# A change to a kernel

A Trainium2 kernel in raw Bass. Each change is traced through the code before it is run; then its result is given, and at the end why.

## The inputs

The reference program's inputs, by name, type and shape:

~~~text
x: float32 [6250, 128]
src: int32 [200000]
dst: int32 [200000]
edge_type_2: int32 [200000]
edge_type_64: int32 [200000]
edge_weight: float32 [200000]
L0_gnn_W_self: float32 [128, 128]
L0_gnn_b_self: float32 [128]
L0_gnn_W_msg: float32 [128, 128]
L0_gnn_b_msg: float32 [128]
L0_gnn_rel_emb: float32 [64, 128]
L1_gnn_W0: float32 [128, 128]
L1_gnn_b0: float32 [128]
L1_gnn_W1: float32 [128, 128]
L1_gnn_b1: float32 [128]
L1_gnn_attention: float32 [2, 4, 32]
L1_gnn_scale: float32 [2, 4, 32]
L1_gnn_offset: float32 [2, 4, 32]
L2_gnn_W_data: float32 [128, 128]
L2_gnn_b_data: float32 [128]
L2_gnn_W_control: float32 [128, 128]
L2_gnn_b_control: float32 [128]
L2_gnn_W_self: float32 [128, 128]
L2_gnn_b_self: float32 [128]
L3_gnn_W: float32 [128, 128]
L3_gnn_b: float32 [128]
~~~

## The kernel

This version passes the check below. Parts that the changes do not touch are left out, as marked.

~~~python
import concourse.bass as bass
from concourse import mybir
from contextlib import ExitStack
P = 128
ALU = mybir.AluOpType
ACT = mybir.ActivationFunctionType
AX = mybir.AxisListType
F32 = mybir.dt.float32
F32R = mybir.dt.float32r
BF16 = mybir.dt.bfloat16
I32 = mybir.dt.int32
U32 = mybir.dt.uint32
U8 = mybir.dt.uint8
RMAX = bass.bass_isa.ReduceOp.max
QUAD = 4
GROUP = 16
PAIR = 4
HEADS = 4
XW = 132
REC = 16
F_W = 1
H_DL, H_SL = 0, 4
B_REL, B_TYPE, B_TS, B_TD = 12, 13, 14, 15
NTE = 50
def gnn_four_layers_kernel(nc, t, out):
    N, D = t["x"].shape
    E = t["src"].shape[0]
    REL = t["L0_gnn_rel_emb"].shape[0]
    RSHIFT = 19
    RECIP = -(-(1 << RSHIFT) // (-(-N // P)))
    NT = -(-N // P)
    COLS = -(-(-(-E // P)) // (2 * GROUP)) * 2 * GROUP
# ... lines 33 to 35 left out
    BUCKETS = NT * NT
    NOV = -(-(SLOTS // P) // (2 * PAIR)) * 2 * PAIR
    NREC = BUCKETS + NOV
    assert D == P and N <= PAD and NT < 64 and COLS % PADS == 0 and REL <= 64
# ... lines 40 to 43 left out
    with ExitStack() as ctx:
        def sb(name, shape, dt, c=ctx):
            return c.enter_context(nc.sbuf_tensor(name, shape, dt))
        def sem(name, c=ctx):
            return c.enter_context(nc.semaphore(name))
        def ps(name, shape, c, dt=F32):
            return c.enter_context(nc.psum_tensor(name, shape, dt))
# ... lines 51 to 54 left out
        def twice(ap, n):
            return ap.unsqueeze(2).broadcast_to([P, n, 2])
        def equal(v, o, pairs, n, w, at=0):
            return v.tensor_tensor(o.rearrange("p n (a b) -> p n a b", b=2),
                                   iota_b[:, at:at + w].rearrange("p (a b) -> p a b", b=2).unsqueeze(1).broadcast_to([P, n, w // 2, 2]),
                                   pairs.unsqueeze(2).broadcast_to([P, n, w // 2, 2]), ALU.is_equal)
        def equal_both(v, o, pairs, n, w):
            return v.tensor_tensor(o.rearrange("p n k (a b) -> p (n k) a b", b=2),
                                   iota_b[:, 0:w].rearrange("p (a b) -> p a b", b=2).unsqueeze(1).broadcast_to([P, 2 * n, w // 2, 2]),
                                   pairs.unsqueeze(2).broadcast_to([P, 2 * n, w // 2, 2]), ALU.is_equal)
# ... lines 65 to 70 left out
        iota_b = sb("iota_b", [P, 2 * P], BF16)
        ident_f = sb("ident_f", [P, P], F32)
        eps = sb("eps", [P, 2], F32)
        deg_out = sb("deg_out", [P, NT], F32)
        one_b = sb("one_b", [P, 1], BF16)
        n_over = sb("n_over", [1, 1], I32)
        relx = sb("relx", [P, 3, P], BF16)
        relw = sb("relw", [REL, P + 1], F32)
        B = sb("B", [P, NT, P], F32)
        terms_at = nc.sbuf_base
        SUMS_BYTES = -(-NT * XW * 4 // 32) * 32
        ROW = 2 * P + 2
        terms = sb("terms", [P, (SUMS_BYTES + NT * ROW * 4) // 2], BF16)
        X = terms[:, 0:NT * 3 * P].rearrange("p (t s d) -> p t s d", s=3, d=P)
        early = terms[:, NT * 3 * P:NT * 6 * P]
        A1 = terms[:, 0:NT * XW * 2].bitcast(F32).rearrange("p (t w) -> p t w", w=XW)
        Xr = nc.alloc_sbuf_tensor_at("Xr", [P, NT, ROW], F32R, offset=terms_at + SUMS_BYTES)
        deg_in = sb("deg_in", [P, NT], F32)
        with ExitStack() as c1:
            zero_b = sb("zero_b", [P, P], BF16, c1)
            ident_b = sb("ident_b", [P, P], BF16, c1)
            ones_f = sb("ones_f", [P, P], F32, c1)
            earlier = sb("earlier", [P, QUAD, P], F32, c1)
            before = earlier[:, QUAD - 1, :]
            after = sb("after", [P, P], F32, c1)
            td_b = sb("td_b", [P, COLS + GROUP], BF16, c1)
            tiles_p = sb("tiles_p", [P, COLS + GROUP, 2, 2], BF16, c1)
            ts_p, td_p = tiles_p[:, :, 0, :], tiles_p[:, :, 1, :]
            ts64_b = sb("ts64_b", [P, COLS + GROUP], BF16, c1)
            own = sb("own", [P, COLS], F32, c1)
            bucket = sb("bucket", [NT, NT], F32, c1)
            key = sb("key", [P, COLS + GROUP], F32, c1)
            rec = early[:, 0:(COLS + GROUP) * REC // 2].bitcast(F32).rearrange("p (c w) -> p c w", w=REC // 4)
            null = sb("null", [P, 8 * GROUP, REC // 4], F32, c1)
            run = sb("run", [NT, 2, 2, NT], F32, c1)
            rec_h = rec[:, :, :].bitcast(BF16)
            rec_8 = rec[:, :, :].bitcast(U8)
# ... lines 108 to 114 stand in the diff
            prep = sem("prep", c1)
            null_ok = sem("null_ok", c1)
            nulled = sem("nulled", c1)
            c0 = ExitStack()
            psrc = sb("psrc", [P, COLS], I32, c0)
            pdst = sb("pdst", [P, COLS], I32, c0)
            esrc = sb("esrc", [P, COLS], I32, c0)
            edst = sb("edst", [P, COLS], I32, c0)
# ... lines 123 to 129 stand in the diff
                    for a, b in by_sixteens(full):
                        eng.dma_start(tl[a:b, :], t[name][a * COLS:b * COLS].rearrange("(p c) -> p c", c=COLS)).then_inc(done, 16)
                    if rest:
                        eng.dma_start(tl[full:full + 1, 0:rest], t[name][full * COLS:E].rearrange("(p c) -> p c", p=1)).then_inc(done, 16)
                LOAD = 16 * (len(by_sixteens(full)) + (1 if rest else 0))
# ... lines 135 to 148 stand in the diff
                    n = 0
                    for a in range(0, NREC, step):
                        b = min(a + step, NREC)
                        sp.dma_start(r[:, a * W:b * W], null[:, 0:b - a, :].rearrange("p c w -> p (c w)")).then_inc(nulled, 16)
                        n += 16
                @block.gpsimd
                def _(gp):
                    gp.iota(esrc[:, :].rearrange("p (a b) -> p a b", b=PADS), pattern=[[0, COLS // PADS], [1, PADS]],
                            base=PAD, channel_multiplier=0).then_inc(pads, 1)
                    gp.iota(edst[:, :].rearrange("p (a b) -> p a b", a=PADS), pattern=[[1, PADS], [0, COLS // PADS]],
                            base=PAD, channel_multiplier=0).then_inc(pads, 1)
                    gp.iota(iota_f[:, :], pattern=[[1, P]], base=0, channel_multiplier=0,
                            allow_small_or_imprecise_dtypes=True).then_inc(consts, 1)
                    gp.iota(iota_b[:, :], pattern=[[1, 2 * P]], base=0, channel_multiplier=0,
                            allow_small_or_imprecise_dtypes=True).then_inc(consts, 1)
                    gp.iota(bucket[:, :], pattern=[[1, NT]], base=0, channel_multiplier=NT,
                            allow_small_or_imprecise_dtypes=True).then_inc(consts, 1)
                    for m, v in ((ident_f, 0.0), (ident_b, 0.0), (earlier.rearrange("p k n -> p (k n)"), 1.0), (after, 1.0)):
                        gp.memset(m[:, :], v).then_inc(pool_step, 1)
                    gp.memset(ones_f[:, :], 1.0).then_inc(consts, 1)
                    gp.memset(zero_b[:, :], 0.0).then_inc(consts, 1)
                    gp.memset(one_b[:, :], 1.0).then_inc(consts, 1)
                    gp.memset(eps[:, 0:1], 1e-5).then_inc(consts, 1)
                    gp.memset(eps[:, 1:2], 1e-9).then_inc(consts, 1)
                    gp.wait_ge(pool_step, 4)
                    for m in (ident_f, ident_b):
                        gp.affine_select(out=m[:, :], in_=m[:, :], compare_op=ALU.not_equal, fill=1.0,
                                         base=0, pattern=[[-1, P]], channel_multiplier=1).then_inc(consts, 1)
                    gp.affine_select(out=before, in_=before, compare_op=ALU.is_gt, fill=0.0,
# ... lines 178 to 183 stand in the diff
                    def link(ins):
                        n[0] += 1
                        ins.then_inc(prep, 1)
                        v.wait_ge(prep, n[0])
                    v.memset(ety2[:, :], 0).then_inc(pads, 1)
                    v.memset(ety64[:, :], 0).then_inc(pads, 1)
                    v.memset(ew[:, :], 0.0).then_inc(pads, 1)
                    link(v.memset(null[:, :, :], 0.0))
                    v.memset(null_h[:, :, H_DL:H_DL + 2], -1.0).then_inc(null_ok, 1)
                    v.memset(null_h[:, :, H_SL:H_SL + 2], -1.0).then_inc(null_ok, 1)
                    for a in (td_b, ts64_b, key):
                        link(v.memset(a[:, COLS:COLS + GROUP], 0.0))
# ... lines 196 to 283 stand in the diff
                htd = sb("htd2", [P, 2, GROUP, NTE + P], BF16, c2)
                dego = sb("dego", [NT, P], F32, c2)
                degs = sb("degs", [P, NT], F32, c2)
                s_deg = sem("s_deg", c2)
                hT = sb("hT", [NT, 2, QUAD, P], F32, c2)
                junk = sb("junk", [P, 2, QUAD, QUAD * P], F32, c2)
                prod = sb("prod", [P, GROUP, 2, NT], F32, c2)
                rank = sb("rank", [P, 2, GROUP], F32, c2)
                base = sb("base", [P, GROUP, 2], F32, c2)
                far = sb("far", [P, GROUP], F32, c2)
                pos = sb("pos", [P, GROUP], I32, c2)
                posl = sb("posl", [P, GROUP], I32, c2)
                posh = sb("posh", [P, GROUP], I32, c2)
                idx = sb("idx", [P, COLS], U32, c2)
                pK = [ps(f"pK{i}", [P, 512], c2) for i in range(2)]
                pT = [ps(f"pT{i}", [P, 512], c2) for i in range(2)]
                pG = [ps(f"pG{i}", [P, 512], c2) for i in range(2)]
                pR = ps("pR", [P, 512], c2)
                DEPTH = 2
                HALF = GROUP // 2
                s_hot = sem("s_hot", c2)
                s_turned = sem("s_turned", c2)
                s_ht = sem("s_ht", c2)
                s_run = sem("s_run", c2)
                s_look = sem("s_look", c2)
                s_rank = sem("s_rank", c2)
                s_base = sem("s_base", c2)
                s_pos = sem("s_pos", c2)
                s_idx = sem("s_idx", c2)
                s_sent = [sem(f"s_sent{i}", c2) for i in range(2)]
                WT = sb("WT0", [P, 2, P], F32, c2)
                wnat = sb("wnat0", [P, 3, P], F32, c2)
                relT = sb("relT0", [P, REL], F32, c2)
                rel_r = sb("rel_r0", [REL, P], F32, c2)
                bias = sb("bias0", [P, 2, P], F32, c2)
                xT = sb("xT0", [P, 2, QUAD, P], F32, c2)
                msg = junk[:, 0, 0, :].rearrange("p (n d) -> p n d", d=P)
# ... lines 321 to 333 left out
                with nc.Block() as block:
                    @block.vector
                    def _(v):
                        v.sem_inc(s_rank, DEPTH)
                        v.sem_inc(s_base, DEPTH)
                        def hot(g, par):
                            cols = bass.ds(g * GROUP, GROUP)
                            equal(v, hts[:, par, :, :], ts_p[:, cols, :], GROUP, NTE)
                            equal(v, htd[:, par, :, 0:NTE], td_p[:, cols, :], GROUP, NTE)
                            ins = equal(v, htd[:, par, :, NTE:NTE + P], rec_h[:, cols, H_SL:H_SL + 2], GROUP, P)
                            ins.then_inc(s_hot, 1)
                        def places(g, par, hf):
                            h = 2 * g + hf
                            mine = slice(hf * HALF, (hf + 1) * HALF)
                            cols = bass.ds(g * GROUP + hf * HALF, HALF)
# ... lines 349 to 353 left out
                            v.scalar_tensor_tensor(out=far[:, mine], in0=base[:, mine, 0], scalar=float(P), in1=base[:, mine, 1],
                                                   op0=ALU.is_ge, op1=ALU.mult).then_inc(s_pos, 1)
# ... lines 356 to 358 left out
                            v.tensor_tensor(pos[:, mine], far[:, mine], own[:, cols], ALU.add).then_inc(s_pos, 1)
                            v.wait_ge(s_pos, h * 8 + 5)
                            v.tensor_scalar(posl[:, mine], pos[:, mine], P - 1, None, ALU.bitwise_and).then_inc(s_pos, 1)
                            v.tensor_scalar(posh[:, mine], pos[:, mine], 7, None, ALU.logical_shift_right).then_inc(s_pos, 1)
                            v.wait_ge(s_pos, h * 8 + 7)
                            v.scalar_tensor_tensor(out=idx[:, cols], in0=posl[:, mine], scalar=float(NREC), in1=posh[:, mine],
                                                   op0=ALU.mult, op1=ALU.add).then_inc(s_idx, 1)
                            v.sem_inc(s_pos, 1)
                        hot(0, 0)
                        with v.Fori(0, NG2) as i:
                            for par in range(2):
                                g = 2 * i + par
                                for w in range(GROUP // QUAD):
                                    q = g * (GROUP // QUAD) + w
                                    v.wait_ge(s_turned, q + 1)
                                    for k in range(QUAD):
                                        col = w * QUAD + k
                                        ins = v.scalar_tensor_tensor(out=junk[:, w % 2, k, 0:(k + 1) * P], in0=pK[w % 2][:, 0:(k + 1) * P], scalar=key[:, bass.ds(g * GROUP + col, 1)],
                                                                     in1=earlier[:, QUAD - 1 - k:QUAD, :].rearrange("p k n -> p (k n)"), op0=ALU.is_equal, op1=ALU.mult, accum_out=rank[:, par, col:col + 1])
                                    ins.then_inc(s_rank, 1)
                                    v.wait_ge(s_look, q + 3)
                                    v.tensor_tensor(prod[:, w * QUAD:(w + 1) * QUAD, :, :], pG[w % 2][:, 0:QUAD * 2 * NT].rearrange("p (k a b) -> p k a b", k=QUAD, a=2),
                                                    htd[:, par, w * QUAD:(w + 1) * QUAD, 0:NT].unsqueeze(2).broadcast_to([P, QUAD, 2, NT]), ALU.mult).then_inc(s_base, 1)
                                    if w % 2 == 1:
                                        places(g, par, w // 2)
                                    if w == 1:
                                        hot(g + 1, 1 - par)
                        v.wait_ge(s_deg, 1)
                        v.tensor_copy(dego[:, :], pR[0:NT, NTE:NTE + P]).then_inc(s_deg, 1)
# ... lines 388 to 392 left out
                        def link(ins):
                            n[0] += 1
                            ins.then_inc(s_link, 1)
                            v.wait_ge(s_link, n[0])
                        link(v.memset(relx[:, :, :], 0.0))
                        v.memset(relw[:, P:P + 1], 1.0)
                        v.wait_ge(s_wt, 4)
                        link(v.tensor_copy(relw[:, 0:P], pK[1][0:REL, 0:P]))
                        link(v.tensor_copy(relx[0:REL, 0, :], pK[1][0:REL, 0:P]))
                        link(v.tensor_tensor(rel_r[:, :], pK[1][0:REL, 0:P], relx[0:REL, 0, :], ALU.subtract))
                        link(v.tensor_copy(relx[0:REL, 1, :], rel_r[:, :]))
                        link(v.tensor_tensor(relx[0:REL, 2, :], rel_r[:, :], relx[0:REL, 1, :], ALU.subtract))
                        for j, (a, b) in enumerate(PARTS):
# ... lines 406 to 408 left out
                            wide = [bias[:, w, :].unsqueeze(1).broadcast_to([P, b - a, P]) for w in range(2)]
# ... lines 410 to 419 left out
                    def _(pe):
                        pe.sem_inc(s_look, DEPTH)
                        pe.matmul(pR[0:NT, 0:2 * P], zero_b[:, 0:NT], iota_b[:, :], start=True, stop=False, skip_group_check=True)
                        def keys_and_turn(q, w, par, g):
# ... lines 424 to 429 left out
                            for k in range(QUAD):
                                mm = pe.matmul(pT[w % 2][0:NT, k * P:(k + 1) * P], hts[:, par, w * QUAD + k, 0:NT], ident_b[:, :], start=True, stop=True)
                            mm.then_inc(s_turned, 1)
                        pe.wait_ge(s_hot, 1)
                        keys_and_turn(0, 0, 0, 0)
                        with pe.Fori(0, NG2) as i:
                            for par in range(2):
                                g = 2 * i + par
                                for w in range(GROUP // QUAD):
# ... lines 439 to 449 left out
                                    for k in range(QUAD):
                                        mm = pe.matmul(pG[w % 2][:, k * 2 * NT:(k + 1) * 2 * NT], hT[:, w % 2, k, :], run[:, w % 2, :, :].rearrange("p a b -> p (a b)"), start=True, stop=True)
                                    mm.then_inc(s_look, 1)
                        pe.matmul(pR[0:NT, 0:2 * P], zero_b[:, 0:NT], iota_b[:, :], start=False, stop=True, skip_group_check=True).then_inc(s_deg, 1)
# ... lines 454 to 460 left out
                        pe.transpose(pK[0][:, 2 * P:2 * P + REL], wnat[0:REL, 2, :], ident_f[0:REL, 0:REL]).then_inc(s_wt, 1)
                        pe.wait_ge(s_wc, 2)
                        pe.matmul(pK[1][0:REL, 0:P], relT[:, :], WT[:, 0, :], start=True, stop=True).then_inc(s_wt, 1)
# ... lines 464 to 466 left out
                        def turn_x(j):
# ... lines 468 to 470 left out
                            for k in range(b - a):
                                mm = pe.transpose(pK[j % 2][:, k * P:(k + 1) * P], B[:, a + k, :], ident_f[:, :])
                            mm.then_inc(s_tp, 1)
                        turn_x(0)
                        for j, (a, b) in enumerate(PARTS):
# ... lines 476 to 480 left out
                            for w, p in enumerate((pT, pG)):
                                for k in range(b - a):
                                    mm = pe.matmul(p[j % 2][:, k * P:(k + 1) * P], xT[:, j % 2, k, :], WT[:, w, :], start=True, stop=True)
                            mm.then_inc(s_y, 1)
                    @block.scalar
                    def _(act):
                        act.sem_inc(s_ht, DEPTH)
                        with act.Fori(0, NG2) as i:
                            for par in range(2):
                                g = 2 * i + par
                                for w in range(GROUP // QUAD):
                                    q = g * (GROUP // QUAD) + w
                                    act.wait_ge(s_turned, q + 1)
                                    act.wait_ge(s_look, q + 1)
                                    act.activation(run[:, w % 2, 0, :], pR[0:NT, 0:NT], ACT.Copy).then_inc(s_run, 1)
                                    act.activation(hT[:, w % 2, :, :].rearrange("p k n -> p (k n)"), pT[w % 2][0:NT, 0:QUAD * P], ACT.Copy).then_inc(s_ht, 1)
                        act.wait_ge(s_deg, 4)
                        act.activation(degs[:, :], degs[:, :], ACT.Sqrt).then_inc(s_deg, 1)
                        act.wait_ge(s_wt, 3)
                        act.activation(WT[:, :, :].rearrange("p w n -> p (w n)"), pK[0][:, 0:2 * P], ACT.Copy).then_inc(s_wc, 1)
                        act.activation(relT[:, :], pK[0][:, 2 * P:2 * P + REL], ACT.Copy).then_inc(s_wc, 1)
                        for j, (a, b) in enumerate(PARTS):
                            act.wait_ge(s_tp, j + 1)
                            if j >= 2:
                                act.wait_ge(s_y, j - 1)
                            act.activation(xT[:, j % 2, 0:b - a, :].rearrange("p n d -> p (n d)"), pK[j % 2][:, 0:(b - a) * P], ACT.Copy).then_inc(s_xt, 1)
                    @block.sync
                    def _(sp):
                        for j, w in enumerate(("L0_gnn_W_msg", "L0_gnn_W_self")):
                            sp.dma_start(wnat[:, j, :], t[w]).then_inc(s_load, 16)
                        sp.dma_start(wnat[0:REL, 2, :], t["L0_gnn_rel_emb"]).then_inc(s_load, 16)
                        for j, w in enumerate(("L0_gnn_b_msg", "L0_gnn_b_self")):
                            sp.dma_start(bias[:, j, :], t[w].rearrange("(a n) -> a n", a=1).broadcast_to([P, P])).then_inc(s_load, 16)
                        last = P - 1
                        assert 0 < N - last * NT < NT
                        sp.wait_ge(s_pad, 1)
                        for a, b in by_sixteens(last):
                            sp.dma_start(B[a:b, :, :], t["x"][a * NT:b * NT, :].rearrange("(p t) d -> p t d", t=NT)).then_inc(s_load, 16)
                        sp.dma_start(B[last:P, 0:N - last * NT, :], t["x"][last * NT:N, :].rearrange("(p t) d -> p t d", p=P - last)).then_inc(s_load, 16)
                    @block.gpsimd
                    def _(gp):
                        gp.memset(B[96:P, N - (P - 1) * NT:NT, :], 0.0).then_inc(s_pad, 1)
                        gp.wait_ge(nulled, 16 * -(-NREC // (8 * GROUP)))
                        for g in range(4 * NG2):
                            gp.wait_ge(s_idx, g + 1)
                            for k in range(g * HALF, (g + 1) * HALF):
                                gp.indirect_dma_start(rec_d, bass.IndirectOffsetOnAxis(ap=idx[:, k:k + 1], axis=0), rec[:, k, :], None).then_inc(s_sent[g % 2], 16)
                        gp.wait_ge(s_sent[0], 2 * NG2 * 16 * HALF)
                        gp.wait_ge(s_sent[1], 2 * NG2 * 16 * HALF)
# ... lines 530 to 533 left out
        A = sb("A", [P, NT, XW], F32)
# ... lines 535 to 574 left out
        def aggregate_shared(mode, name, acc):
# ... lines 576 to 580 left out
            with ExitStack() as c:
# ... lines 582 to 597 left out
                with nc.Block() as block:
                    if mode == "relation":
                        @block.sync
                        def _(sp):
                            sp.wait_ge(s_block, 16)
                            sp.dma_start(recs[:, :, :], records[:, 0:RC, :]).then_inc(s_recs, 16)
                        @block.gpsimd
                        def _(gp):
                            gp.memset(acc[:, :, :], 0.0).then_inc(s_clear, 1)
                    @block.vector
                    def _(v):
# ... lines 609 to 626 left out
                        def hot(g, at, par):
                            v.wait_ge(s_c, g + 1)
                            these = bass.ds(at, PAIR)
                            if mode == "weighted":
                                v.tensor_tensor(h2[:, par, :, :], iota_f[:, :].unsqueeze(1).broadcast_to([P, PAIR, P]),
                                                over_h[:, these, H_DL].unsqueeze(2).broadcast_to([P, PAIR, P]), ALU.is_equal)
                                for k in range(PAIR):
                                    ins = v.tensor_scalar(h1[:, par, k, :], iota_f[:, 0:P], over_sl[:, bass.ds(at + k, 1)],
                                                          over[:, bass.ds(at + k, 1), F_W], ALU.is_equal, ALU.mult)
                            else:
# ... lines 637 to 641 left out
                                ins = equal(v, h1[:, par, :, 0:P], over_h[:, these, H_SL:H_SL + 2], PAIR, P)
# ... lines 643 to 648 left out
                        def add(o, j):
                            for par in range(2):
# ... lines 651 to 653 left out
                                for k in range(PAIR):
                                    v.wait_ge(s_acc, (g + 2) * PAIR + k)
                                    dst = acc[:, bass.ds(bs[k], 1), 0:width].rearrange("p a w -> p (a w)")
                                    ins = v.tensor_tensor(dst, dst, pO[par][:, k, 0:width], ALU.add)
                                    if mode == "typed":
                                        dst = A1[:, bass.ds(bs[k], 1), 0:P].rearrange("p a w -> p (a w)")
                                        v.tensor_tensor(dst, dst, pO[par][:, k, P:2 * P], ALU.add)
                                        number = A1[:, bass.ds(bs[k], 1), P]
                                        ins = v.tensor_tensor(number, number, pC[par][:, k, 0:1], ALU.add)
# ... lines 663 to 687 left out
                    def _(act):
# ... lines 689 to 715 left out
                    def _(pe):
                        pe.sem_inc(s_c, DEPTH)
                        pe.sem_inc(s_o, DEPTH)
                        def table(g, par):
# ... lines 720 to 723 left out
                            for k in range(PAIR):
                                if by_source:
                                    mm = pe.matmul(pC[par][:, k, 0:P], h1[:, par, k, 0:P], h2[:, par, k, :], start=True, stop=True)
                                    if mode == "relation":
                                        mm = pe.matmul(pC[par][:, k, P:2 * P], h3[:, par, k, :], h2[:, par, k, :], start=True, stop=True)
                                    else:
                                        mm = pe.matmul(pC[par][:, k, P:2 * P], h1[:, par, k, P:2 * P], h2[:, par, k, :], start=True, stop=True)
                                else:
                                    mm = pe.matmul(pC[par][:, k, :], h2[:, par, k, :], h1[:, par, k, :], start=True, stop=True)
                            mm.then_inc(s_c, 1)
                        count = pe.value_load(n_over[0:1, 0:1], min_val=0, max_val=NOV)
                        def block_of_chunks(o):
                            pe.wait_ge(s_codes, o * CONV + CONV)
                            apart(pe)
                            with pe.Fori(0, NJ) as j:
                                i = o * NJ + j
                                with pe.If(i * (2 * PAIR) < count):
                                    table(2 * i, 0)
                                    table(2 * i + 1, 1)
                                    for par in range(2):
# ... lines 744 to 747 left out
                                        for k in range(PAIR):
# ... lines 749 to 751 left out
                                            if mode == "weighted":
                                                mm = pe.matmul(o_k, Cs[:, par, k, :], A[:, bass.ds(As[k], 1), :].rearrange("p a w -> p (a w)"), start=True, stop=True)
                                            elif mode == "typed":
                                                for h in range(2):
                                                    for s in range(2):
                                                        mm = pe.matmul(pO[par][:, k, h * P:(h + 1) * P], Cs[:, par, k, h * P:(h + 1) * P],
# ... lines 758 to 777 left out
        def aggregate_own(mode, name, acc, k):
# ... lines 779 to 784 left out
            NHB = 4 if mode == "relation" else 2
            AHEAD = 3 if mode == "relation" else 2
            nW, nB, nV = len(WEIGHTS[k]), len(BIASES[k]), len(VECTORS[k])
            with ExitStack() as c:
# ... lines 789 to 819 left out
                WT = sb(f"nWT{name}", [P, nW, P], F32, c) if nW else None
# ... lines 821 to 856 left out
                SUMS = len(pO)
# ... lines 858 to 895 left out
                with nc.Block() as block:
# ... lines 897 to 937 left out
                        def _(gp):
                            if mode == "weighted":
                                for i in range(NT):
                                    w = recs[:, i * NT:(i + 1) * NT, F_W]
                                    if i >= 2:
                                        gp.wait_ge(s_hot, (i - 1) * NQ)
                                    gp.tensor_copy(wt[:, i % 2, :, 0, :], twice(w, NT)).then_inc(s_term, 1)
                                    gp.wait_ge(s_term, 3 * i + 1)
                                    if i >= 1:
                                        gp.wait_ge(s_wt, i)
                                    gp.tensor_tensor(wrest, w, wt[:, i % 2, :, 0, 0], ALU.subtract).then_inc(s_term, 1)
                                    gp.wait_ge(s_term, 3 * i + 2)
                                    gp.tensor_copy(wt[:, i % 2, :, 1, :], twice(wrest, NT)).then_inc(s_term, 1)
                                    gp.wait_ge(s_term, 3 * i + 3)
                                    gp.tensor_tensor(wt[:, i % 2, :, 2, :], twice(wrest, NT), wt[:, i % 2, :, 1, :], ALU.subtract).then_inc(s_wt, 1)
                            gp.wait_ge(s_o, NT * U + PRE)
                            gp.memset(A1 if k == 1 else A[:, :, :], 0.0).then_inc(s_wiped, 1)
                            if k == 2:
                                gp.wait_ge(s_step, (NB - 1) * STEPS[k] + 3)
                                gp.memset(A1, 0.0).then_inc(s_wiped, 1)
                            gp.wait_ge(s_wiped, 1 if k == 1 else 3)
# ... lines 959 to 1304 left out
                    def _(act):
# ... lines 1306 to 1396 left out
                        def batch(o, m):
                            for tl in range(G7):
                                i = o * G7 + tl
                                for u in range(U):
                                    n = cut[u + 1] - cut[u]
                                    if mode == "typed":
                                        G = i * U + u
# ... lines 1404 to 1445 left out
                    def _(pe):
                        pe.sem_inc(s_c, PRE)
                        pe.sem_inc(s_o, PRE)
                        def table(i, u):
                            G = i * U + u
# ... lines 1451 to 1598 left out
                    def _(v):
                        v.tensor_reduce(gm[:, 0, :], q.rearrange("p t h -> p h t"), AX.X, ALU.max).then_inc(s_gm, 1)
                        v.wait_ge(s_gp, 1)
                        v.tensor_tensor(q, q, gm[:, 1, :].unsqueeze(1).broadcast_to([P, NT, HEADS]), ALU.subtract).then_inc(s_e, 1)
                        v.wait_ge(s_ex, 1)
                        h = A[:, :, 0:P].rearrange("p t (h d) -> p t h d", h=HEADS)
                        v.tensor_tensor(h, h, q.unsqueeze(3).broadcast_to([P, NT, HEADS, DV]), ALU.mult).then_inc(s_e, 1)
                    @block.gpsimd
                    def _(gp):
                        gp.wait_ge(s_gm, 1)
                        gp.partition_all_reduce(gm[:, 1, :], gm[:, 0, :], P, RMAX).then_inc(s_gp, 1)
                    @block.scalar
                    def _(act):
                        act.wait_ge(s_e, 1)
                        act.activation(q, q, ACT.Exp).then_inc(s_ex, 1)
# ... lines 1614 to 1619 left out
                    def _(v):
                        v.tensor_scalar(high[:, :, :].bitcast(I32), A[:, T, 0:P].bitcast(I32), -(1 << 12), None, ALU.bitwise_and).then_inc(s_r, 1)
                        v.wait_ge(s_r, NB)
                        v.tensor_tensor(Xr[:, T, P:2 * P], A[:, T, 0:P], high[:, :, :], ALU.subtract).then_inc(s_x1, 1)
                    @block.scalar
                    def _(act):
                        act.wait_ge(s_r, NB)
                        act.activation(Xr[:, T, 0:P], high[:, :, :], ACT.Copy).then_inc(s_x0, 1)
# ... lines 1628 to 1657 left out
~~~

## The check

Each version is built for the chip and then run in the instruction-level simulator with its race detector on. The run must end, and the outputs must be finite and agree with the reference within bounds. A version can fail by a data race, a semaphore race, a deadlock, NaN or inf, wrong values, a read of memory that it has not written, or a refusal by the build. The simulator fills memory that was never written with NaN and refuses most reads of bytes that still belong to an earlier tile. The race detector takes semaphore waits and drains, with what follows from them, as order. Queue order serves between TensorE's matmuls and transposes, except in the row-tile case below; on another engine it does not order a compute instruction's write after an earlier compute instruction's read, whatever the distance. It also counts as data races, when nothing orders them, two engines on one PSUM bank and 32-partition quadrant, reads included; two matmuls from different row tiles of one tiling mode into one bank and quadrant; and two Pool instructions in which different Q7 cores both read or both write the same 16 partitions, the cores being counted from each operand's start partition. A wait on an engine's compute instruction covers its earlier compute instructions. Most reads of SBUF or PSUM bytes last written under another tensor's name are refused, padding included.

## Change 1, to the kernel above

~~~diff
--- before.py
+++ after.py
@@ -108,7 +108,8 @@
             null_h = null[:, :, :].bitcast(BF16)
             null_8 = null[:, :, :].bitcast(U8)
             loads = sem("loads", c1)
-            ends = sem("ends", c1)
+            ends = [sem(f"ends{i}", c1) for i in range(2)]
+            placed, tiled = sem("placed", c1), sem("tiled", c1)
             pads = sem("pads", c1)
             consts = sem("consts", c1)
             pool_step = sem("pool_step", c1)
@@ -123,7 +124,22 @@
             ety2 = sb("ety2", [P, COLS], I32, c0)
             ety64 = sb("ety64", [P, COLS], I32, c0)
             ew = sb("ew", [P, COLS], F32, c0)
+            pH = ps("pH", [NT, 512], c0)
+            pB = ps("pB", [P, 512], c0)
+            h_tiles = sb("h_tiles", [P, 2, GROUP, 2, NTE], BF16, c0)
+            hts, htd = h_tiles[:, :, :, 0, :], h_tiles[:, :, :, 1, :]
+            dst_f = sb("dst_f", [P, 2, COLS], F32, c0)
+            cnt = sb("cnt", [NT, NT], F32, c0)
+            cnti = sb("cnti", [NT, NT], I32, c0)
+            incl = sb("incl", [NT, NT], F32, c0)
+            hot = sem("hot", c0)
+            filled = sem("filled", c0)
+            counted = sem("counted", c0)
+            ostep = sem("ostep", c0)
+            tri_done = sem("tri_done", c0)
+            HN = COLS // (2 * GROUP)
             with nc.Block() as block:
+                PADDED = 7
                 full = E // COLS
                 rest = E - full * COLS
                 def load_edges(eng, tl, name, done):
@@ -135,14 +151,47 @@
                 @block.scalar
                 def _(act):
                     act.wait_ge(pads, 5)
+                    act.wait_ge(ends[0], LOAD)
+                    act.wait_ge(ends[1], LOAD)
                     for tl, name in ((ety2, "edge_type_2"), (ety64, "edge_type_64"), (ew, "edge_weight")):
                         load_edges(act, tl, name, loads)
+                    act.wait_ge(placed, 1)
+                    act.wait_ge(prep, PADDED)
+                    act.activation(ts_p[:, 0:COLS, :], twice(esrc[:, :], COLS), ACT.Copy).then_inc(tiled, 1)
+                    act.activation(key[:, 0:COLS], esrc[:, :], ACT.Copy, scale=64.0).then_inc(filled, 1)
+                    act.activation(own[:, :], esrc[:, :], ACT.Copy, scale=float(NT * P)).then_inc(filled, 1)
+                    act.activation(ts64_b[:, 0:COLS], esrc[:, :], ACT.Copy, scale=64.0).then_inc(filled, 1)
+                    act.wait_ge(placed, 2)
+                    act.activation(dst_f[:, 0, :], edst[:, :], ACT.Copy).then_inc(filled, 1)
+                    act.activation(dst_f[:, 1, :], edst[:, :], ACT.Copy, scale=float(P)).then_inc(filled, 1)
+                    act.activation(td_b[:, 0:COLS], edst[:, :], ACT.Copy)
+                    act.activation(rec_h[:, 0:COLS, H_SL:H_SL + 2], twice(psrc[:, :], COLS), ACT.Copy)
+                    act.activation(rec_h[:, 0:COLS, H_DL:H_DL + 2], twice(pdst[:, :], COLS), ACT.Copy)
+                    act.activation(rec_8[:, 0:COLS, B_TS], esrc[:, :], ACT.Copy)
+                    act.activation(rec_8[:, 0:COLS, B_TD], edst[:, :], ACT.Copy)
+                    act.wait_ge(loads, 3 * LOAD)
+                    act.activation(rec[:, 0:COLS, F_W], ew[:, :], ACT.Copy).then_inc(filled, 1)
+                @block.tensor
+                def _(pe):
+                    pe.matmul(pH[:, 0:NT], zero_b[:, 0:NT], zero_b[:, 0:NT], start=True, stop=False, skip_group_check=True).then_inc(counted, 2)
+                    with pe.Fori(0, HN) as i:
+                        for par in range(2):
+                            pe.wait_ge(hot, 2 * i + par + 1)
+                            for k in range(GROUP):
+                                mm = pe.matmul(pH[:, 0:NT], hts[:, par, k, 0:NT], htd[:, par, k, 0:NT], start=False, stop=False, skip_group_check=True)
+                            mm.then_inc(counted, 1)
+                    pe.matmul(pH[:, 0:NT], zero_b[:, 0:NT], zero_b[:, 0:NT], start=False, stop=True, skip_group_check=True).then_inc(counted, 1)
+                    pe.wait_ge(ostep, 5)
+                    pe.matmul(pB[0:NT, 0:1], after[0:NT, 0:NT], incl[:, NT - 1:NT], start=True, stop=True).then_inc(tri_done, 1)
+                    pe.matmul(pB[0:1, 8:9], incl[:, NT - 1:NT], ones_f[0:NT, 0:1], start=True, stop=True).then_inc(tri_done, 1)
                 @block.sync
                 def _(sp):
                     sp.wait_ge(pads, 5)
-                    for tl, name in ((esrc, "src"), (edst, "dst")):
-                        load_edges(sp, tl, name, ends)
+                    for tl, name, done in ((esrc, "src", ends[0]), (edst, "dst", ends[1])):
+                        load_edges(sp, tl, name, done)
                     sp.wait_ge(null_ok, 2)
+                    sp.wait_ge(ends[0], LOAD)
+                    sp.wait_ge(ends[1], LOAD)
                     r = rec_d.rearrange("(p c) w -> p (c w)", p=P)
                     W = REC // 4
                     step = 8 * GROUP
@@ -178,6 +227,13 @@
                                      base=0, pattern=[[-1, P]], channel_multiplier=1).then_inc(consts, 1)
                     gp.affine_select(out=after[:, :], in_=after[:, :], compare_op=ALU.is_gt, fill=0.0,
                                      base=0, pattern=[[1, P]], channel_multiplier=-1).then_inc(consts, 1)
+                    gp.wait_ge(filled, 5)
+                    gp.tensor_tensor(key[:, 0:COLS], key[:, 0:COLS], dst_f[:, 0, :], ALU.add)
+                    gp.tensor_tensor(own[:, :], own[:, :], dst_f[:, 1, :], ALU.add)
+                    gp.wait_ge(filled, 6)
+                    gp.wait_ge(loads, 3 * LOAD)
+                    gp.tensor_scalar(rec_8[:, 0:COLS, B_TYPE], ety2[:, :], 0.0, 1.0, ALU.is_equal, ALU.is_lt)
+                    gp.tensor_scalar(rec_8[:, 0:COLS, B_REL], ety64[:, :], 0.0, float(REL - 1), ALU.max, ALU.min)
                 @block.vector
                 def _(v):
                     n = [0]
@@ -196,88 +252,42 @@
                     for a in (ts_p, td_p):
                         link(v.memset(a[:, COLS:COLS + GROUP, :], 0.0))
                     link(v.memset(rec[:, COLS:COLS + GROUP, :], 0.0))
-                    v.wait_ge(ends, 2 * LOAD)
                     def place_and_tile(p, e):
                         link(v.tensor_scalar(p[:, :], e[:, :], float(RECIP), None, ALU.mult))
                         link(v.tensor_scalar(p[:, :], p[:, :], RSHIFT, None, ALU.logical_shift_right))
-                        link(v.scalar_tensor_tensor(out=e[:, :], in0=p[:, :], scalar=-float(NT), in1=e[:, :], op0=ALU.mult, op1=ALU.add))
+                        v.scalar_tensor_tensor(out=e[:, :], in0=p[:, :], scalar=-float(NT), in1=e[:, :], op0=ALU.mult, op1=ALU.add).then_inc(placed, 1)
+                    v.wait_ge(ends[0], LOAD)
                     place_and_tile(psrc, esrc)
-                    link(v.tensor_copy(ts_p[:, 0:COLS, :], twice(esrc[:, :], COLS)))
+                    v.wait_ge(ends[1], LOAD)
                     place_and_tile(pdst, edst)
+                    v.wait_ge(placed, 2)
                     link(v.tensor_copy(td_p[:, 0:COLS, :], twice(edst[:, :], COLS)))
+                    v.wait_ge(tiled, 1)
                     v.wait_ge(consts, 12)
-            with ExitStack() as c2:
-                pH = ps("pH", [NT, 512], c2)
-                pB = ps("pB", [P, 512], c2)
-                h_tiles = sb("h_tiles", [P, 2, GROUP, 2, NTE], BF16, c2)
-                hts, htd = h_tiles[:, :, :, 0, :], h_tiles[:, :, :, 1, :]
-                cnt = sb("cnt", [NT, NT], F32, c2)
-                cnti = sb("cnti", [NT, NT], I32, c2)
-                incl = sb("incl", [NT, NT], F32, c2)
-                hot = sem("hot", c2)
-                filled = sem("filled", c2)
-                counted = sem("counted", c2)
-                ostep = sem("ostep", c2)
-                tri_done = sem("tri_done", c2)
-                HN = COLS // (2 * GROUP)
-                with nc.Block() as block:
-                    @block.vector
-                    def _(v):
-                        def onehots(g_first, par):
-                            cols = bass.ds(g_first, GROUP)
-                            equal_both(v, h_tiles[:, par, :, :, :], tiles_p[:, cols, :, :].rearrange("p n k b -> p (n k) b"), GROUP, NTE).then_inc(hot, 1)
-                        with v.Fori(0, HN) as i:
-                            for par in range(2):
-                                v.wait_ge(counted, 2 * i + par + 1)
-                                onehots(i * 2 * GROUP + par * GROUP, par)
-                        v.wait_ge(loads, 3 * LOAD)
-                        v.tensor_scalar(rec_8[:, 0:COLS, B_TYPE], ety2[:, :], 0.0, None, ALU.not_equal)
-                        v.tensor_scalar(rec_8[:, 0:COLS, B_REL], ety64[:, :], 0.0, float(REL - 1), ALU.max, ALU.min)
-                        v.wait_ge(filled, 3)
-                        v.tensor_tensor(key[:, 0:COLS], key[:, 0:COLS], edst[:, :], ALU.add)
-                        v.scalar_tensor_tensor(out=own[:, :], in0=edst[:, :], scalar=float(P), in1=own[:, :], op0=ALU.mult, op1=ALU.add)
-                        v.wait_ge(counted, 2 * HN + 3)
-                        n = [0]
-                        def link(ins):
-                            n[0] += 1
-                            ins.then_inc(ostep, 1)
-                            v.wait_ge(ostep, n[0])
-                        link(v.tensor_scalar(cnti[:, :], pH[:, 0:NT], float(P - 1), None, ALU.add))
-                        link(v.tensor_scalar(cnti[:, :], cnti[:, :], 7, None, ALU.logical_shift_right))
-                        link(v.tensor_scalar(cnt[:, :], cnti[:, :], -1.0, 0.0, ALU.add, ALU.max))
-                        link(v.tensor_tensor_scan(incl[:, :], ones_f[0:NT, 0:NT], cnt[:, :], 0.0, ALU.mult, ALU.add))
-                        link(v.tensor_tensor(cnt[:, :], incl[:, :], cnt[:, :], ALU.subtract))
-                        link(v.tensor_tensor(cnt[:, :], cnt[:, :], bucket[:, :], ALU.subtract))
-                        v.wait_ge(tri_done, 2)
-                        link(v.tensor_scalar(cnt[:, :], cnt[:, :], pB[0:NT, 0:1], float(BUCKETS - 1), ALU.add, ALU.add))
-                        link(v.tensor_scalar(run[:, :, 1, :], cnt[:, :].unsqueeze(1).broadcast_to([NT, 2, NT]),
-                                             float(P), None, ALU.mult))
-                        link(v.tensor_copy(n_over[:, :], pB[0:1, 8:9]))
-                    @block.scalar
-                    def _(act):
-                        act.activation(key[:, 0:COLS], esrc[:, :], ACT.Copy, scale=64.0).then_inc(filled, 1)
-                        act.activation(own[:, :], esrc[:, :], ACT.Copy, scale=float(NT * P)).then_inc(filled, 1)
-                        act.activation(ts64_b[:, 0:COLS], esrc[:, :], ACT.Copy, scale=64.0).then_inc(filled, 1)
-                        act.activation(td_b[:, 0:COLS], edst[:, :], ACT.Copy)
-                        act.activation(rec_h[:, 0:COLS, H_SL:H_SL + 2], twice(psrc[:, :], COLS), ACT.Copy)
-                        act.activation(rec_h[:, 0:COLS, H_DL:H_DL + 2], twice(pdst[:, :], COLS), ACT.Copy)
-                        act.activation(rec_8[:, 0:COLS, B_TS], esrc[:, :], ACT.Copy)
-                        act.activation(rec_8[:, 0:COLS, B_TD], edst[:, :], ACT.Copy)
-                        act.wait_ge(loads, 3 * LOAD)
-                        act.activation(rec[:, 0:COLS, F_W], ew[:, :], ACT.Copy)
-                    @block.tensor
-                    def _(pe):
-                        pe.matmul(pH[:, 0:NT], zero_b[:, 0:NT], zero_b[:, 0:NT], start=True, stop=False, skip_group_check=True).then_inc(counted, 2)
-                        with pe.Fori(0, HN) as i:
-                            for par in range(2):
-                                pe.wait_ge(hot, 2 * i + par + 1)
-                                for k in range(GROUP):
-                                    mm = pe.matmul(pH[:, 0:NT], hts[:, par, k, 0:NT], htd[:, par, k, 0:NT], start=False, stop=False, skip_group_check=True)
-                                mm.then_inc(counted, 1)
-                        pe.matmul(pH[:, 0:NT], zero_b[:, 0:NT], zero_b[:, 0:NT], start=False, stop=True, skip_group_check=True).then_inc(counted, 1)
-                        pe.wait_ge(ostep, 5)
-                        pe.matmul(pB[0:NT, 0:1], after[0:NT, 0:NT], incl[:, NT - 1:NT], start=True, stop=True).then_inc(tri_done, 1)
-                        pe.matmul(pB[0:1, 8:9], incl[:, NT - 1:NT], ones_f[0:NT, 0:1], start=True, stop=True).then_inc(tri_done, 1)
+                    def onehots(g_first, par):
+                        cols = bass.ds(g_first, GROUP)
+                        equal_both(v, h_tiles[:, par, :, :, :], tiles_p[:, cols, :, :].rearrange("p n k b -> p (n k) b"), GROUP, NTE).then_inc(hot, 1)
+                    with v.Fori(0, HN) as i:
+                        for par in range(2):
+                            v.wait_ge(counted, 2 * i + par + 1)
+                            onehots(i * 2 * GROUP + par * GROUP, par)
+                    v.wait_ge(counted, 2 * HN + 3)
+                    o = [0]
+                    def link(ins):
+                        o[0] += 1
+                        ins.then_inc(ostep, 1)
+                        v.wait_ge(ostep, o[0])
+                    link(v.tensor_scalar(cnti[:, :], pH[:, 0:NT], float(P - 1), None, ALU.add))
+                    link(v.tensor_scalar(cnti[:, :], cnti[:, :], 7, None, ALU.logical_shift_right))
+                    link(v.tensor_scalar(cnt[:, :], cnti[:, :], -1.0, 0.0, ALU.add, ALU.max))
+                    link(v.tensor_tensor_scan(incl[:, :], ones_f[0:NT, 0:NT], cnt[:, :], 0.0, ALU.mult, ALU.add))
+                    link(v.tensor_tensor(cnt[:, :], incl[:, :], cnt[:, :], ALU.subtract))
+                    link(v.tensor_tensor(cnt[:, :], cnt[:, :], bucket[:, :], ALU.subtract))
+                    v.wait_ge(tri_done, 2)
+                    link(v.tensor_scalar(cnt[:, :], cnt[:, :], pB[0:NT, 0:1], float(BUCKETS - 1), ALU.add, ALU.add))
+                    link(v.tensor_scalar(run[:, :, 1, :], cnt[:, :].unsqueeze(1).broadcast_to([NT, 2, NT]),
+                                         float(P), None, ALU.mult))
+                    link(v.tensor_copy(n_over[:, :], pB[0:1, 8:9]))
             c0.close()
             with ExitStack() as c2:
                 hts = sb("hts2", [P, 2, GROUP, NTE], BF16, c2)
~~~

### Trace

1. Hunks in order.
 - Semaphores: `ends` becomes `ends[0]`, `ends[1]`; `placed` and `tiled` are new.
 - `c0` now also holds `pH`, `pB`, `h_tiles`, `dst_f`, `cnt`, `cnti`, `incl` and the counting semaphores; `PADDED = 7`.
 - Scalar: extra waits on `ends`, then the fills of `ts_p`, `key`, `own`, `ts64_b`, `dst_f`, `td_b`, `rec`.
 - Tensor: the histogram into `pH` and the two matmuls into `pB` move into the first block.
 - Sync: separate done semaphores, and waits before the null DMAs.
 - Pool: adds on `key` and `own`, `B_TYPE` and `B_REL`.
 - Vector: placement, one-hots and offsets follow in the same block. The second block, with the boundary before it, is gone.

2. `PADDED` against the links on `prep`. `link(v.memset(null...))` gives 1. The loop over `(td_b, ts64_b, key)` gives 2 to 4, the loop over `(ts_p, td_p)` gives 5 and 6, and the `rec` memset gives 7. The scalar wait `act.wait_ge(prep, PADDED)` therefore covers every padding write. Later links only raise the value, each behind the vector's own wait, so no other increment can meet 7 early.

3. Loads. `pads` reaches 5 from two Pool iotas and three vector memsets. Sync then loads `src` with `ends[0]` and `dst` with `ends[1]`; every reader waits for the full `LOAD`. Could one array's completions fill the other's count? The Trainium skill on DMA warns that transfers sharing a semaphore can satisfy a partial count; here each array has its own semaphore and the wait is for its total. The scalar engine issues its three loads after both waits, and readers wait for `3 * LOAD`. Nothing in that chain waits back on the scalar engine.

4. `placed`. The first `place_and_tile` does two links, then writes `esrc` with `placed` going to 1. The second does two links on `pdst`, then `edst`, `placed` 2. Can the second increment meet `wait_ge(placed, 1)`? Both come from one engine, and a link wait after the first increment stands before the second, so 1 is always the `esrc` write. The scalar reads of `esrc` follow 1. The reads of `edst` and `pdst` follow 2, which also covers `psrc`. The vector waits for 2 itself before `tensor_copy(td_p...)`.

5. `filled`. `key` 1, `own` 2, `ts64_b` 3, `dst_f` halves 4 and 5, `F_W` 6. Pool adds after 5, so `key`, `own` and both halves of `dst_f` are written under their names first. It writes `B_TYPE` and `B_REL` after 6, which covers the scalar writes to `rec`, and after `3 * LOAD`. Does the new form of `B_TYPE` give the same value? For type 0, `is_equal` gives 1 and `1 < 1` gives 0; for type 3 it gives 0 and `0 < 1` gives 1. That is the old `not_equal`. All operands are in SBUF, which Pool may access.

6. One-hot ring on the vector. The vector waits `placed` 2, a link for `td_p`, `tiled` 1 for `ts_p`, and `consts` 12. The twelve are three iotas, five memsets and four affine selects, so `iota_b`, `zero_b`, `after`, `ones_f` and `bucket` are complete for the vector. First trip: `counted` at least 1 is met by the 2 of the opening matmul, writing slot 0 and raising `hot` to 1. Slot 1 needs 2, also met. At `i = 1, par = 0` the wait is 3, so the matmuls of slot 0 are finished before it is rewritten. The last wait is `2 * HN + 3`, equal to 2 + 2·HN + 1. The ring closes.

7. Tensor queue from its first instruction. `pe.matmul(pH[:, 0:NT], zero_b[:, 0:NT], zero_b[:, 0:NT], start=True, ...).then_inc(counted, 2)` stands first in the new `@block.tensor` function. Who writes `zero_b`? Only `gp.memset(zero_b[:, :], 0.0).then_inc(consts, 1)`, in the same block, after five iotas, four memsets and the `ones_f` memset. Does any wait stand before the matmul? None: the first is `pe.wait_ge(hot, 1)` inside the loop, after it. In the old code this matmul opened a second block, behind a first block in which the vector had waited for `consts` 12; the removed boundary supplied the order.

8. Test of that finding. Could the vector's wait on `consts` help? It orders only what comes after `hot`: the loop matmuls, the closing `zero_b` matmul, and `after` and `ones_f` behind `ostep` 5. The opening matmul waits on nothing and increments `counted`, which the vector waits on, so the order runs the other way. Trainium's architecture page says engines have their own instruction streams and meet only through semaphores. The read of `zero_b` by TensorE and its write by Pool are therefore unordered on every schedule.

9. Data consequence. The matmul may start at block entry, while Pool still has ten instructions ahead of the `zero_b` memset. It can read never-written bytes, which are NaN in the simulator. That is a second face of the same missing wait, and depends on timing, whereas the lack of order does not.

10. Remaining places. `pH` and `pB` take two banks, released by `c0.close()` before the seven of the next scope. The vector reads `pH` after the last `counted`. The reads of `pB` follow `tri_done` 2. The null DMAs follow `null_ok` 2 and only read `null`. These close.

11. Weighing. Semaphore counts, placement and the Pool arithmetic hold. The opening matmul on `zero_b` has no order with the Pool memset that fills it, on any schedule. The forecast is a data race on `zero_b`, with the read of unwritten bytes and its NaN as the nearest alternative report.

Verdict before the run: it fails with a data race (chance of passing: 4 in 100).

### Result

The version read memory that it had not written, or went out of bounds.

~~~text
RuntimeError: Attempt to read data for sbuf tensor zero_b (id: 19) accessed memory that's uninitialized
~~~

## Trying a fix

Steps 7 to 9 of the trace found this fault: the message's sbuf tensor `zero_b` (id 19) is the operand of the opening `pH` matmul, which no wait holds behind Pool's memset. The repair must wait on `consts` in the tensor queue; 12 covers that fifth increment and every later constant.

~~~diff
--- before.py
+++ after.py
@@ -174,4 +174,5 @@
                 @block.tensor
                 def _(pe):
+                    pe.wait_ge(consts, 12)
                     pe.matmul(pH[:, 0:NT], zero_b[:, 0:NT], zero_b[:, 0:NT], start=True, stop=False, skip_group_check=True).then_inc(counted, 2)
                     with pe.Fori(0, HN) as i:
~~~

The wait puts the `zero_b` memset before both of its readers, and `after` and `ones_f` before theirs. Twelve is the whole total of `consts`, and Pool reaches it before its own `filled` wait, so no cycle forms; `counted` keeps its counts. The remaining risk is a fault hidden behind the early stop, perhaps in the Pool arithmetic or in the tighter scope `c0`. The printed waits on `filled`, `placed` and `tiled` close, so passing is likely. Chance of passing: 87 in 100.

The patched version passed the check.

The run confirms that the wait removes the refused read and that no further fault shows; the patched version was not run on a chip. The patch cures the fault and keeps the merged block. It gives up only the opening matmul's early start, and `hot` already held the loop behind `consts` 12. The forecast's "both of its readers" is true of this block only: two later matmuls into `pR` also read `zero_b`, behind the block's end.

## Why change 1 failed

The deciding rule is in the Trainium skill's architecture page: engines meet only through semaphores. Before the change the end of the first block, in which the vector waited for the constants, stood before the tensor queue's first instruction. A chip does not refuse the read; it would likely use stale bytes as operands, starting the `pH` count from garbage instead of zero (not run).

The trace in hindsight. Steps 7 and 8 reached the cause; step 11 chose the wrong report. Step 9 says the read "depends on timing, whereas the lack of order does not", and step 11 ranks the race first. That assumed, unchecked, that the race report would come before the uninitialized read.

Step 9's own count was enough to reverse it: with ten Pool instructions ahead of the memset and nothing ahead of the matmul, the read comes first on any likely schedule. The check refuses this read of unwritten memory when it occurs, and at that moment the conflicting write has not yet been made. Step 9's NaN in `pH` was likewise not reached, and the patched version's wait removes it too.

Step 10's "only read `null`" is incomplete: those DMAs also write `rec_d`. The counts in steps 2, 4, 5 and 6 hold on recount.

To carry over. When two blocks are merged, check each moved compute instruction, the first on each queue above all: whatever it needs of earlier compute instructions that the old boundary ordered, and that queue order between TensorE's matmuls and transposes does not serve, must now be ordered by a wait or an explicit drain that stands before it, a new one or one already there. If the reader stands first on its queue and the writer behind several instructions, nothing wrote the bytes earlier, and the read is one that the check refuses, forecast the unwritten read before the race.
